# A change to a kernel

A Trainium2 kernel in raw Bass. Each change is traced through the code before it is run; then its result is given, and at the end why.

## The inputs

From the reference program:

~~~python
kernel_name = 'mk_decoder_preln_d1_seqx_r4_104d21'
~~~

The reference program's inputs, by name, type and shape:

~~~text
x: float32 [8, 512, 256]
ctx_1024: float32 [8, 512, 256]
mask_BxSxS2_ik1: int32 [8, 512, 512]
L0_attn_ln_g: float32 [256]
L0_attn_ln_b: float32 [256]
L0_attn_w_qkvb: float32 [256, 1024]
L0_attn_b_qkvb: float32 [1024]
L0_attn_w_out: float32 [256, 256]
L0_attn_b_out: float32 [256]
L0_xattn_gamma: float32 [256]
L0_xattn_beta: float32 [256]
L0_ffn_ln_g: float32 [256]
L0_ffn_ln_b: float32 [256]
L0_ffn_w1: float32 [1024, 256]
L0_ffn_w2: float32 [256, 1024]
~~~

## The kernel

This version passes the check below. Parts that the changes do not touch are left out, as marked.

~~~python
import math
from contextlib import ExitStack
import numpy as np
import concourse.bass as bass
from concourse import mybir
F32 = mybir.dt.float32
BF16 = mybir.dt.bfloat16
I32 = mybir.dt.int32
ALU = mybir.AluOpType
ACT = mybir.ActivationFunctionType
AX = mybir.AxisListType
P = 128
B, S, D = 8, 512, 256
NH, HD = 16, 16
# ... lines 15 to 19 left out
CT = 16
NCK = S // CT
CW = NH * CT
# ... lines 23 to 32 left out
SAMPLES, SAMPLE, SAMPLE_EVERY = (5, 8), (48, 96), (48, 256)
# ... lines 34 to 39 left out
def on_act(u):
    return sum(t not in SCALED_ON_DVE for t in range(u + 1))
# ... lines 42 to 54 stand in the diff
SCALED_ON_POOL = [*range(26), 27]
SCALED_ON_DVE_LAST = [26, 28, 29, 30, 31]
GROUP_OF = [[first <= n < end for first, end in GROUPS].index(True) for n in range(NT)]
def in_pairs(first):
    return {first[q] + k: [4 * q + 2 * k, 4 * q + 2 * k + 1] for q in range(len(first)) for k in range(2)}
# ... lines 60 to 84 left out
class Chain:
    def __init__(self, engine, sem):
        self.engine, self.sem, self.k = engine, sem, 0
    def issue(self, instruction):
        self.k += 1
        instruction.then_inc(self.sem, 1)
        return self.k
    def need(self, place):
        self.engine.wait_ge(self.sem, place)
    def __call__(self, instruction):
        self.need(self.issue(instruction))
    def restart(self):
        self.engine.sem_clear(self.sem)
        self.k = 0
def decoder(nc, x, ctx, mask, ln_g, ln_b, w_qkvb, b_qkvb, w_out, b_out, x_gamma, x_beta,
# ... lines 100 to 105 left out
    with ExitStack() as stack:
        def sb(name, shape, dt=F32):
            return stack.enter_context(nc.sbuf_tensor(name, shape, dt))
        def sem(name):
            return stack.enter_context(nc.semaphore(name))
# ... lines 111 to 113 left out
        ones = sb("ones", [P, P])
# ... lines 115 to 129 left out
        wabs = sb("wabs", [P, 8])
        wsum = sb("wsum", [P, 2])
# ... lines 132 to 142 left out
        def take(n):
            at[0] += n
            assert at[0] <= ARENA
            return arena[:, at[0] - n:at[0]]
        y = arena[:, ARENA - NT * D:ARENA].rearrange("p (n d) -> p n d", n=NT)
        xc = y
        ctx_s = [take(NW * D).rearrange("p (k n) -> p k n", k=NW) for _ in range(2)]
        mask_s = [take(NW * S).bitcast(I32).rearrange("p (w n) -> p w n", w=NW) for _ in range(2)]
# ... lines 151 to 153 left out
        cbuf = take(NH * 48)
        sq = take(CW)
        betas_at = at[0]
        beta = [take(CW) for _ in range(4)]
        attn = [take(NH * P) for _ in range(2)]
        PR = take(1920)
# ... lines 160 to 166 stand in the diff
        sexp = sexp_flat.rearrange("p (h n) -> p h n", h=NH)
        kexp = kexp_flat.rearrange("p (b n) -> p b n", b=NH // 2)
        wq_s = wq_flat.rearrange("p (c n) -> p c n", c=DC)
        bb_s = take(D)
        block16 = take(P)
        nT += [take(D).rearrange("p (c t) -> p c t", c=DC) for _ in range(2)]
        mixed_s = take(D)
        assert at[0] <= ARENA - NT * D, at[0]
        for c0, m0 in ((third, third + NW * D), (betas_at, betas_at + 4 * CW + NH * P)):
# ... lines 176 to 178 left out
        vector_rows = PR[0:6 * DC, 0:P]
# ... lines 180 to 196 left out
        kq = [padded[:, 2 * k + 1, :] for k in range(4)]
# ... lines 198 to 261 left out
        ps = [stack.enter_context(nc.psum_tensor(f"ps{k}", [P, 512], F32)) for k in range(4)]
        psG = stack.enter_context(nc.psum_tensor("psG", [P, 1024], F32))
# ... lines 264 to 269 left out
        (consts, dve, pool_own, tern_ready, tern_T, tern_out, abs_ready, abs_sum,
         stat_ready, biases_ready, factors_ready, rounded, bounded, x_sums) = [sem(n) for n in (
             "consts dve pool_own tern_ready tern_T tern_out abs_ready abs_sum "
             "stat_ready biases_ready factors_ready rounded bounded x_sums").split()]
        w_in, vec_in, vec_T, vec_ready, wo_in, wraw_in, const_in = (
            sem(n) for n in "w_in vec_in vec_T vec_ready wo_in wraw_in const_in".split())
        x_in = [sem(f"x_in{k}") for k in range(len(X_GROUPS))]
        xs_in = [sem(f"xs_in{k}") for k in range(4)]
        (u_done, ut_ready, far_used, pre2, prod1, prod2, sexp_dve, kt_ready, rn_ready, k_ready, c_ready, x_done) = [
            sem(n) for n in ("u_done ut_ready far_used pre2 prod1 prod2 sexp_dve kt_ready rn_ready k_ready c_ready "
                             "x_done").split()]
        (sexp_act, upd_out, ust_ready, kexp_ready, att_out, kraw_ready, oT_ready, dq_ready, beta_ready, nT_ready, qe_ready,
         xn_ready, xr_ready) = [sem(n) for n in (
             "sexp_act upd_out ust_ready kexp_ready att_out kraw_ready oT_ready dq_ready beta_ready nT_ready qe_ready "
             "xn_ready xr_ready").split()]
        (s_mm, uT_mm, g1_mm, g2_mm, ret_mm, rn_T, att_mm, k_mm, q_mm, beta_mm, n_mm, o_mm, w_mm, xn_T) = [
            sem(n) for n in ("s_mm uT_mm g1_mm g2_mm ret_mm rn_T att_mm k_mm q_mm beta_mm n_mm o_mm w_mm "
                             "xn_T").split()]
        att_masked, xb_ready, seeded, half_masked, pool_chain = (sem(n) for n in "att_masked xb_ready seeded half_masked pool_chain".split())
        ctx_in = [sem(f"ctx_in{k}") for k in range(4)]
        (ctx_T, ctxT_ready, q_ready, q_T, qT_ready, logit_mm, logit_ready, prob_ready,
         prob_T, probT_ready, pv_ready, y_ready) = [sem(n) for n in (
             "ctx_T ctxT_ready q_ready q_T qT_ready logit_mm logit_ready prob_ready "
             "prob_T probT_ready pv_ready y_ready").split()]
        (hq_ready, hq_T, hqT_ready, up_mm, act_own, gabs,
         gr_ready, gc_ready, ga_ready, gd_ready, down_mm, out_ready, stored) = [sem(n) for n in (
# ... lines 296 to 302 stand in the diff
         h_ready, h_last, habs_ready, cand_taken) = [sem(n) for n in (
             "means_known squares_known q_known yn_known hn_known hn_ready xbeta_ready y_scaled x2_ready h_scaled "
             "h_ready h_last habs_ready cand_taken").split()]
        found = sem("found")
        part = [sem(f"part{k}") for k in range(2)]
        whole = [sem(f"whole{k}") for k in range(2)]
        slow_part = [sem(f"slow_part{k}") for k in range(2)]
        slow_whole = [sem(f"slow_whole{k}") for k in range(2)]
        slow_own = [sem(f"slow_own{k}") for k in range(2)]
        scale_ready = [sem(f"scale_ready{k}") for k in range(2)]
# ... lines 313 to 329 left out
        def load_x(engine, k, b):
            first, last = X_GROUPS[k]
            rows = x[b:b + 1, first * CT:last * CT, :].rearrange("a (n t) d -> t (a n) d", t=CT)
            engine.dma_start(xc[b * CT:(b + 1) * CT, first:last, :], rows).then_inc(x_in[k], 16)
        @block.sync
        def _(sp):
# ... lines 336 to 351 left out
            for j in range(NCK):
# ... lines 353 to 357 left out
                if j == NCK - 2:
                    sp.wait_ge(ret_mm, NCK)
                    for t, vec in ((xg_s, x_gamma), (xb_s, x_beta), (fg_s, f_g), (fb_s, f_b)):
                        sp.dma_start(t[:, :], everywhere(vec)).then_inc(const_in, 16)
                if j == NCK - 1:
                    sp.wait_ge(u_done, NCK)
# ... lines 364 to 367 left out
            sp.wait_ge(o_mm, NCK)
# ... lines 369 to 379 left out
        def _(pool):
            G = nc.gpsimd
            G.memset(ident[:, :], 0.0).then_inc(pool_own, 1)
            G.memset(block16[:, :], -1.0).then_inc(pool_own, 1)
            G.memset(ones[:, :], 1.0).then_inc(consts, 1)
# ... lines 385 to 416 left out
            def key_norms(m):
                pool.wait_ge(seeded, m + 1)
# ... lines 419 to 424 left out
            def x_added(j):
                pool.wait_ge(mixed_out, j + 1)
# ... lines 427 to 451 left out
            own(G.memset(half, -0.5))
            for m in range(3):
# ... lines 454 to 461 stand in the diff
                    x_added(j - 1)
                if j + 3 < NCK:
                    key_norms(j + 3)
                if j in FACTORS_AT:
                    late_inputs(FACTORS_AT[j])
# ... lines 467 to 471 left out
            x_added(NCK - 1)
# ... lines 473 to 496 left out
            def roots(first, end, root, gain, floor, shift, ready):
# ... lines 498 to 500 left out
                G.tensor_tensor(shift[:, first:end], s1[:, first:end], root[:, first:end], ALU.mult).then_inc(ready, 1)
# ... lines 502 to 535 left out
        def _(act):
# ... lines 537 to 547 left out
            def updates_out(j):
                act.wait_ge(u_done, j + 1)
                act.wait_ge(uT_mm, j)
                A.activation(upd.rearrange("p (h t) -> p h t", t=CT),
                             cbuf.rearrange("p (h s) -> p h s", s=48)[:, :, 0:CT], ACT.Copy).then_inc(upd_out, 1)
# ... lines 553 to 567 left out
            def attention_out(j, r):
# ... lines 569 to 571 left out
                A.activation(attn[j % 2][:, r * 512:(r + 1) * 512], ps[(2, 0)[r % 2]][:, :], ACT.Copy).then_inc(att_out, 1)
            def keys(m):
                act.wait_ge(k_mm, m + 1)
                act.wait_ge(n_mm, m)
                for f in range(DC):
                    A.activation(kq[m % 4][:, f * P:(f + 1) * P], ps[1][:, f * P:(f + 1) * P], ACT.Identity,
                                 bias=bcol[:, DC + f:DC + f + 1])
                    last = A.activation(sq[:, f * P:(f + 1) * P], ps[1][:, f * P:(f + 1) * P], ACT.Square,
                                        bias=bcol[:, DC + f:DC + f + 1])
                last.then_inc(kraw_ready, 1)
            def key_sums_out(m):
# ... lines 583 to 588 stand in the diff
                A.activation(mixed_s, ps[2][:, 0:D], ACT.Copy).then_inc(mixed_out, 1)
            def outputs_turned(j):
                act.wait_ge(o_mm, j + 1)
                act.wait_ge(w_mm, j)
                A.activation(oT.rearrange("p (h t) -> p h t", t=CT),
                             psR[j % 2][:, :].rearrange("p (h k t) -> p h k t", k=2, t=CT)[:, :, 1], ACT.Copy, scale=-1.0).then_inc(oT_ready, 1)
            def queries(m):
                act.wait_ge(q_mm, m + 1)
                for f in range(DC):
                    last = A.activation(kq[m % 4][:, CW + f * P:CW + (f + 1) * P], ps[2][:, f * P:(f + 1) * P], ACT.Identity,
# ... lines 599 to 612 left out
            def queries_by_parity(j):
                act.wait_ge(att_mm, 4 * j)
                act.wait_ge(dq_ready, j + 1)
                for e in range(2):
                    last = A.activation(qe[:, :, e, :], kq[j % 4][:, CW:2 * CW].rearrange("p (f t) -> p f t", f=DC),
                                        ACT.Copy, scale=nparity[:, e:e + 1])
# ... lines 619 to 625 left out
            def residual(j):
                act.wait_ge(xn_ready, j + 1)
# ... lines 628 to 634 stand in the diff
                for i in range(first, first + 3):
                    if x_moments.k >= 2:
                        x_moments.need(x_moments.k - 1)
# ... lines 638 to 643 stand in the diff
                                                 accum_out=rstd[:, i:i + 1]))
            def weights_summed(p):
# ... lines 646 to 649 left out
                A.activation(w1q[:, 0:2, :].rearrange("p c n -> p (c n)"), wraw_piece(p), ACT.Abs,
                             accum_out=wabs[:, p:p + 1]).then_inc(abs_ready, 1)
            def weights_rounded(p):
                act.wait_ge(factors_ready, 1)
                A.activation(wraw_piece(p), wraw_piece(p), ACT.Copy, scale=rgam[:, p // 4:p // 4 + 1],
                             bias=ROUND).then_inc(rounded, 1)
            def weights_ternary(p):
                act.wait_ge(bounded, p + 1)
# ... lines 658 to 666 stand in the diff
                    for p in range(2 * (j - 12), 2 * (j - 12) + 2):
                        weights_rounded(p)
                elif 16 <= j < 20:
                    for p in range(2 * (j - 16), 2 * (j - 16) + 2):
                        weights_ternary(p)
            def weights_turned(q):
                act.wait_ge(tern_T, q + 1)
                if q < 2:
                    A.activation(w1t[:, q, :], ps[q][:, :].bitcast(BF16), ACT.Copy).then_inc(tern_out, 1)
                else:
                    A.activation(flat(w2t[:, 4 * (q - 2):4 * (q - 2) + 4, :]), psT[q - 2].bitcast(BF16), ACT.Copy).then_inc(tern_out, 1)
            def row_sums(i):
# ... lines 679 to 682 left out
                A.activation(scrap[i % 2], xs[:, i, :], ACT.Copy, accum_out=s1[:, i:i + 1]).then_inc(act_own, 1)
            def row_means(w):
                act.wait_ge(act_own, (w + 1) * B)
                A.activation(qs[:, w * B:(w + 1) * B], s1[:, w * B:(w + 1) * B], ACT.Copy, scale=-1.0 / D).then_inc(means_known, 1)
# ... lines 687 to 714 left out
            def context_whole(b, c):
                act.wait_ge(ctx_T, DC * b + c + 1)
                A.activation(ctxT[b][:, c, :], context_bank(b, c), ACT.Copy).then_inc(ctxT_ready, 1)
            def context_piece(b, p):
# ... lines 719 to 721 left out
                A.activation(ctxT[b % 2][:, p // 2, p % 2 * D:p % 2 * D + D], piece_bank, ACT.Copy).then_inc(ctxT_ready, 1)
# ... lines 723 to 740 left out
            def query_turned(n):
# ... lines 742 to 744 left out
                A.activation(flat(nT[n % 2][:, :, :]), query_bank(n), ACT.Copy, scale=-1.0 / math.sqrt(D)).then_inc(qT_ready, 1)
# ... lines 746 to 751 left out
            def probabilities_turned(n):
# ... lines 753 to 755 left out
                A.activation(probT[n % 2], ps[prob_bank(n)][:, :], ACT.Copy).then_inc(probT_ready, 1)
# ... lines 757 to 777 left out
            def exists(i):
                return 0 <= i < NCK
# ... lines 780 to 790 left out
            for m in range(3):
# ... lines 792 to 794 left out
                if m == 0:
                    scaled_by_feature(1)
                    key_sums_out(0)
                else:
                    normed_x(2 * m)
                    key_sums_out(m)
# ... lines 801 to 803 left out
            act.wait_ge(biases_ready, 1)
            act.wait_ge(consts, CONSTS)
# ... lines 806 to 817 stand in the diff
                    scaled_by_feature(j + 3)
                if exists(j) and j < NCK - 1:
# ... lines 820 to 825 stand in the diff
                    context_whole(1, 1)
                    softmax(0)
                if exists(j):
                    early_work(j)
                    early_stats(j)
                    for _ in range(QUERIES_AT.get(j, 0)):
# ... lines 832 to 834 left out
                if exists(m + 2):
                    normed_x(m + 2)
                if exists(j):
                    residual(j)
                    attention_out(j, 2)
                    attention_out(j, 3)
                if exists(j - 1):
# ... lines 842 to 847 stand in the diff
                    act.wait_ge(squares_known, 3 * B)
                    A.activation(scrap[0][:, 0:1], ones[:, 0:1], ACT.Exp)
                if exists(j - 1):
                    mixed_copied(j - 1)
                if j == NCK - 1:
# ... lines 853 to 887 left out
            def quantised(i):
# ... lines 889 to 891 left out
                A.activation(hq[i % 2][:, :], absb[i % 2][:, :], ACT.Copy, bias=-ROUND).then_inc(hq_ready, 1)
            def turned(i):
# ... lines 894 to 896 left out
                A.activation(hqT[i % 2][:, :], psT[i % 2].bitcast(BF16), ACT.Copy).then_inc(hqT_ready, 1)
            def gelu(i, f):
                n = i * FC + f
                act.wait_ge(up_mm, n + 1)
                A.activation(gT[:, n * 512:(n + 1) * 512], ps[n % 3][:, :], ACT.Gelu, scale=deq[:, 0:1]).then_inc(gabs, 1)
# ... lines 902 to 934 left out
        def _(v):
# ... lines 936 to 961 left out
            def input_sums(k):
                n0, n1 = X_GROUPS[k]
                a, b, c, e = (stats[:, n0:n1, i] for i in (1, 4, 2, 5))
                total, apart, squares = columns_of(k, *T[0:3])
                own.need(own.k)
                own.issue(V.tensor_tensor(total, a, b, ALU.add))
                apart_known = own.issue(V.tensor_tensor(apart, a, b, ALU.subtract))
                own.issue(V.tensor_tensor(squares, c, e, ALU.add))
                own.need(apart_known)
                own(V.tensor_tensor(apart, apart, apart, ALU.mult))
                own(V.scalar_tensor_tensor(squares, apart, 0.25 * D, squares, ALU.mult, ALU.add))
# ... lines 973 to 991 left out
            def input_factors(k, total, gain):
# ... lines 993 to 995 left out
                if k == 0:
                    V.scalar_tensor_tensor(rs, rs, 1.0, ones[:, 0:2], ALU.mult, ALU.add).then_inc(stat_ready, 1)
                else:
                    V.tensor_scalar(rs, rs, 1.0, None, ALU.add).then_inc(stat_ready, 1)
                own.need(own.k)
            def input_total(k):
# ... lines 1002 to 1008 stand in the diff
            C16 = cbuf.rearrange("p (h s) -> p h s", s=48)[:, :, 0:CT]
            g2 = G2.rearrange("p (q t s) -> p q t s", t=4, s=4)
            g3 = G3.rearrange("p (q t s) -> p q t s", t=2, s=4)
            def solve(j, between):
                g2h = G2.rearrange("p (h a n) -> p h a n", a=2, n=16)
                g3h = G3.rearrange("p (h a n) -> p h a n", a=4, n=8)
                g4h = G4.rearrange("p (h a) -> p h a", a=8)
                far = psG[:, :].rearrange("p (h t s) -> p h t s", t=8, s=8)
                for t in range(1, CT):
                    if t == 8:
                        v.wait_ge(g1_mm, 2 * (j + 1))
                    if t % 4 == 3:
                        continue
                    if t % 2:
                        own(V.tensor_tensor(red[:, 0:NH], g4h[:, :, t // 2], C16[:, :, t - 1], ALU.mult))
                        own(V.tensor_tensor(C16[:, :, t], C16[:, :, t], red[:, 0:NH], ALU.add))
                    elif t % 4 == 2:
                        a = t // 4
                        part = prod[:, 0:NH * 8].rearrange("p (h t s) -> p h t s", t=2, s=4)
                        own(V.tensor_tensor(part, g3h[:, :, a].rearrange("p h (t s) -> p h t s", s=4),
                                            C16[:, :, 4 * a:4 * a + 4].rearrange("p h (a s) -> p h a s", a=1).broadcast_to([P, NH, 2, 4]),
                                            ALU.mult))
                        last = V.tensor_reduce(C16[:, :, t:t + 2], part, AX.X, ALU.add)
                        if t == CT - 2:
                            last.then_inc(u_done, 1)
                            v.wait_ge(u_done, j + 1)
                        else:
                            own(last)
                    else:
                        n, a = (8, 0) if t == 8 else (4, t // 8)
                        src = far if n == 8 else g2h[:, :, a].rearrange("p h (t s) -> p h t s", s=4)
                        part = prod[:, 0:NH * n * n].rearrange("p (h t s) -> p h t s", t=n, s=n)
                        sums = red[:, 0:NH * n].rearrange("p (h t) -> p h t", t=n)
                        mult = V.tensor_tensor(part, src,
                                               C16[:, :, t - n:t].rearrange("p h (a s) -> p h a s", a=1).broadcast_to([P, NH, n, n]),
                                               ALU.mult)
                        if n == 8:
                            mult.then_inc(far_used, 1)
                            v.wait_ge(far_used, j + 1)
                        else:
                            own(mult)
                        own(V.tensor_reduce(sums, part, AX.X, ALU.add))
                        if n == 8:
                            own(V.tensor_tensor(sums, sums, beta[j % 4].rearrange("p (h t) -> p h t", t=CT)[:, :, 8:16], ALU.mult))
                        own(V.tensor_tensor(C16[:, :, t:t + n], C16[:, :, t:t + n], sums, ALU.add))
                    for work_on, m in between.get(t, ()):
                        work_on(m)
            def keys_normed(m):
                v.wait_ge(rn_T, m + 1)
                if m >= 2:
                    v.wait_ge(seeded, min(m + 2, NCK))
                key = kq[m % 4][:, 0:CW]
                V.tensor_tensor(key, key, turned_norms_bank(m), ALU.mult).then_inc(k_ready, 1)
            def updates_turned(j):
                v.wait_ge(s_mm, j)
                for half in range(2):
                    V.transpose(utm[:, half * CW:(half + 1) * CW],
                                cbuf.rearrange("p (b s) -> p b s", s=96)[:, 4 * half:4 * half + 4, 0:64]).then_inc(ut_ready, 1)
            def over_s(ap, n):
                return ap.rearrange("p q (t a) -> p q t a", a=1).broadcast_to([P, ap.shape[1], ap.shape[2], n])
            def over_t(ap, n):
                return ap.rearrange("p q (a s) -> p q a s", a=1).broadcast_to([P, ap.shape[1], n, ap.shape[2]])
            def scale_near(m):
                v.wait_ge(g2_mm, m + 1)
                v.wait_ge(beta_ready, m + 1)
                bt = beta[m % 4]
                V.tensor_tensor(g2, psG[:, 0:512].rearrange("p (q t s) -> p q t s", t=4, s=4),
# ... lines 1076 to 1081 stand in the diff
                                bt.rearrange("p (q t) -> p q t", t=4)[:, :, 3], ALU.mult).then_inc(pre2, 1)
            def fold_near(m):
                v.wait_ge(pre2, m + 1)
                own.need(own.k)
                folded = red[:, 0:2 * NH * 4].rearrange("p (q s) -> p q s", s=2)
# ... lines 1087 to 1107 stand in the diff
                for r in range(2):
                    rows = slice(32 * r, 32 * r + 32)
                    last = V.tensor_tensor(sexp[rows, :, 32 * r:32 * r + 32], psS[rows, :].rearrange("p (h n) -> p h n", n=32),
                                           block16[rows, 32 * r:32 * r + 32].rearrange("p (a n) -> p a n", a=1).broadcast_to([32, NH, 32]),
                                           ALU.mult)
                last.then_inc(sexp_dve, 1)
            def keys_turned(m):
                v.wait_ge(kexp_ready, m)
                V.transpose(kt, kq[m % 4][:, 0:CW]).then_inc(kt_ready, 1)
# ... lines 1117 to 1186 left out
            def exists(i):
                return 0 <= i < NCK
# ... lines 1189 to 1198 left out
            V.tensor_copy(columns[:, :], ps[2][:, 0:6 * DC]).then_inc(vec_ready, 1)
# ... lines 1200 to 1202 left out
            for e in range(2):
                own(V.tensor_reduce(parity[:, e:e + 1], heads_of[:, e], AX.XY, ALU.add))
# ... lines 1205 to 1207 left out
            input_sums(1)
# ... lines 1209 to 1212 left out
            keys_normed(0)
            near_products(0)
# ... lines 1215 to 1225 stand in the diff
                    updates_turned(j)
                if j == NCK:
                    masked(0)
                    masked(1)
                    least(0)
                    masked(2)
# ... lines 1232 to 1247 stand in the diff
            v.wait_ge(const_in, 64)
            for n in range(STEPS):
# ... lines 1250 to 1306 left out
            def narrowed(k, n_cand, hi, lo):
                values, n_kept = cand[:, 0:n_cand], n_cand // KEPT * 8
                c_f = c_i[:, :].bitcast(F32)
                for s in range(SAMPLES[k]):
                    first = s * SAMPLE_EVERY[k]
                    done = own.issue(V.max(ranks[:, 8 * s:8 * s + 8], cand[:, first:first + SAMPLE[k]]))
                own.need(done)
                V.tensor_reduce(acc2[:, 0:1], ranks[:, 0:8 * SAMPLES[k]].rearrange("p (s e) -> p s e", e=8)[:, :, 7:8],
                                AX.XY, ALU.add).then_inc(part[k], 1)
# ... lines 1316 to 1386 left out
            def in_last_block(k, kept_k):
# ... lines 1388 to 1399 left out
                V.tensor_reduce(row3[0:1, 0:2], at_place, AX.X, ALU.max).then_inc(part[k], 1)
# ... lines 1401 to 1403 left out
            def at_found(k, kept_k, hi, lo):
# ... lines 1405 to 1408 left out
                V.tensor_reduce(tops[:, 0:1], cand2[:, 0:n_kept], AX.X, ALU.max).then_inc(part[k], 1)
# ... lines 1410 to 1510 left out
        @block.tensor
        def _(pe):
            M = nc.tensor
            def ternary_sums():
                pe.wait_ge(abs_ready, 8)
                pe.wait_ge(kraw_ready, 15)
                M.matmul(ps[1][:, 32:40], ones[:, :], wabs[:, :], start=True, stop=True).then_inc(abs_sum, 1)
            def weights_turned(q):
                if q == 0:
                    pe.wait_ge(tern_ready, 8)
                for r in range(8):
                    if q < 2:
                        bank, block = ps[q][:, :], w1q[:, r, q * P:(q + 1) * P]
                    else:
                        bank, block = psT[q - 2], w2q[:, r % 2, (4 * (q - 2) + r // 2) * P:(4 * (q - 2) + r // 2 + 1) * P]
                    last = M.transpose(bank.bitcast(BF16)[:, r * P:(r + 1) * P], block, ident_b[:, :])
# ... lines 1527 to 1535 left out
            def updates_turned(j):
                pe.wait_ge(upd_out, j + 1)
                pe.wait_ge(att_out, 4 * (j + 1))
                pe.wait_ge(beta_ready, min(j + 4, NCK))
                pe.wait_ge(nT_ready, min(j + 5, NCK))
                for f in range(DC):
                    last = M.transpose(ps[0][:, f * P:(f + 1) * P], upd[:, f * P:(f + 1) * P], ident[:, :])
                last.then_inc(uT_mm, 1)
            def near_gram(m):
                pe.wait_ge(prod2, m + 1)
                if m >= 1:
                    pe.wait_ge(far_used, m)
                M.matmul(psG[:, 0:512], block16[:, :], PR[:, 1024:1536], start=True, stop=True)
                M.matmul(psG[:, 512:896], block16[:, :], PR[:, 1536:1920], start=True, stop=True).then_inc(g2_mm, 1)
# ... lines 1550 to 1556 stand in the diff
                pe.wait_ge(sexp_act, m)
                pe.wait_ge(k_ready, m + 1)
                pe.wait_ge(dq_ready, m + 1)
                first = 2 * (m % 4)
                rows = padded[:, first:first + 3, :].rearrange("p z (k h t) -> p h z k t", k=2, t=CT)
                into = psR[m % 2][:, :].rearrange("p (h k t) -> p h k t", k=2, t=CT)
                for h in range(NH):
                    a, b = 1 if h == 0 else 0, 2 if h == NH - 1 else 3
                    last = M.matmul(into[:, h - 1 + a:h - 1 + b], sexp[:, h, :], rows[:, h, a:b],
                                    start=False, stop=True, skip_group_check=True)
                last.then_inc(ret_mm, 1)
            def norms_turned(m):
                pe.wait_ge(rn_ready, m + 1)
                pe.wait_ge(k_ready, m)
# ... lines 1571 to 1575 left out
            def attention(j, r):
                if r == 0:
                    pe.wait_ge(qe_ready, j + 1)
                    if j >= 1:
                        pe.wait_ge(mixed_out, j - 1)
# ... lines 1581 to 1589 left out
            def project(out, m, s, sem):
                for f in range(DC):
                    first = s * D + f * P
# ... lines 1593 to 1595 left out
                last.then_inc(sem, 1)
# ... lines 1597 to 1602 left out
            def keys(m):
                pe.wait_ge(seeded, m)
                project(ps[1], m, 1, k_mm)
            def values(m):
                into = psR[m % 2][:, :].rearrange("p (f b k t) -> p f k b t", f=DC, k=2, t=CT)
                for f in range(DC):
                    first = 2 * D + f * P
# ... lines 1610 to 1614 left out
            def key_sums(m):
                pe.wait_ge(kraw_ready, m + 1)
                pick = block16[:, :].rearrange("p (h d) -> p h d", d=HD)[:, :, 0]
                for f in range(DC):
                    last = M.matmul(ps[1][:, f * B:(f + 1) * B], sq[:, f * P:(f + 1) * P], pick, start=True, stop=True)
                last.then_inc(n_mm, 1)
# ... lines 1621 to 1633 left out
            def mixed(j, m):
                if m < NCK:
                    pe.wait_ge(dq_ready, m + 1)
                else:
                    pe.wait_ge(att_out, min(4 * (j + 2), 4 * NCK))
                pe.wait_ge(oT_ready, j + 1)
                pe.wait_ge(mixed_out, j)
# ... lines 1641 to 1649 left out
            def context_whole(b, c):
                pe.wait_ge(ctx_in[b], 32)
                if b == 0:
                    pe.wait_ge(far_used, NCK)
                else:
                    pe.wait_ge(mixed_out, NCK - 1)
# ... lines 1656 to 1678 left out
            def logits(n):
# ... lines 1680 to 1682 left out
                if n == 0:
                    pe.wait_ge(k_ready, NCK)
                elif n == 2:
                    pe.wait_ge(ust_ready, NCK)
# ... lines 1687 to 1691 left out
            def probabilities(n):
                pe.wait_ge(prob_ready, n + 1)
                if n == 1:
                    pe.wait_ge(mixed_out, NCK)
# ... lines 1696 to 1712 left out
            def exists(i):
                return 0 <= i < NCK
# ... lines 1715 to 1719 left out
            M.transpose(ps[2][:, 0:6 * DC], vector_rows, ident[0:6 * DC, 0:6 * DC]).then_inc(vec_T, 1)
# ... lines 1721 to 1739 left out
            key_sums(2)
# ... lines 1741 to 1743 left out
            for j in range(NCK + 1):
                m = j + 3
                if exists(j - 1):
                    if j - 1 < NCK - 1:
                        state(j - 1)
                if j >= 1 and exists(j + 3):
                    turn(j + 3)
                if j >= 2 and exists(j):
# ... lines 1752 to 1763 stand in the diff
                    context_whole(1, 0)
                    context_whole(1, 1)
                    pe.wait_ge(ctxT_ready, 4)
                if exists(j):
# ... lines 1768 to 1771 left out
                if exists(j - 1):
                    outputs(j - 1)
                if exists(j):
                    attention(j, 2)
                    attention(j, 3)
                if exists(j + 2) and j >= 1:
                    norms_turned(j + 2)
                if exists(m):
# ... lines 1780 to 1782 left out
                        norms_turned(2)
                    pe.wait_ge(att_out, 4 * j + 4)
                elif exists(j + 1):
                    pe.wait_ge(att_out, 4 * j + 3)
                    kept_busy(ps[2], 4)
                if exists(j + 1):
                    near_gram(j + 1)
                if j < NCK <= m:
                    pe.wait_ge(att_out, 4 * j + 4)
                    kept_busy(ps[0], 7)
                if exists(m):
                    betas(m)
                    if j == 0:
                        values(1)
                    keys(m)
                if exists(j - 1):
                    mixed(j - 1, m)
                if j == 11:
                    ternary_sums()
                if j == NCK - 1:
                    context_whole(0, 0)
                    context_whole(0, 1)
                    query(0)
                    query(1)
# ... lines 1807 to 1822 left out
            def combine(part_s, whole_s):
                with pe.Fori(0, BITS + 1) as r:
                    pe.wait_ge(part_s, r + 1)
                    M.matmul(psX[:, 0:1], ones[:, :], acc2[:, 0:1], start=True, stop=True).then_inc(whole_s, 1)
# ... lines 1827 to 1831 left out
                M.matmul(psX[:, 0:2], ones[0:1, :], row2b[0:1, :], start=True, stop=True).then_inc(whole_s, 1)
            def quantile(k):
                pe.wait_ge(part[k], 1)
                M.matmul(psX[:, 0:1], ones[:, :], acc2[:, 0:1], start=True, stop=True).then_inc(whole[k], 1)
                pe.wait_ge(part[k], 1 + EDGES)
                M.matmul(psX[:, 0:EDGES], ones[:, :], counts, start=True, stop=True).then_inc(whole[k], 1)
                for r in range(ROUNDS[k]):
                    pe.wait_ge(part[k], 4 + EDGES + 3 * r)
                    M.matmul(psX[:, 0:3], ones_b, shares[:, 0:3], start=True, stop=True).then_inc(whole[k], 1)
# ... lines 1841 to 1848 left out
                M.matmul(psX[:, 0:len(columns)], ones[0:1, :], row3[0:1, 0:len(columns)], start=True, stop=True).then_inc(whole[k], 1)
# ... lines 1850 to 1856 left out
            def turned(i):
# ... lines 1858 to 1860 left out
                bank = psT[i % 2].bitcast(BF16)
# ... lines 1862 to 1874 left out
            def up_by_token(i, f):
# ... lines 1876 to 1878 left out
                for c in range(DC):
                    first = c * 512 + r * P
# ... lines 1881 to 1898 left out
            for n in range(NT):
# ... lines 1900 to 1904 left out
                for f in range(FC):
                    first = f * 512 + r * P
# ... lines 1907 to 1924 left out
~~~

## The check

Each version is built for the chip and then run in the instruction-level simulator with its race detector on. The run must end, and the outputs must be finite and agree with the reference within bounds. A version can fail by a data race, a semaphore race, a deadlock, NaN or inf, wrong values, a read of memory that it has not written, or a refusal by the build. The simulator fills memory that was never written with NaN and refuses most reads of bytes that still belong to an earlier tile.

## Change 1, to the kernel above

~~~diff
--- before.py
+++ after.py
@@ -42,13 +42,13 @@
 X_GROUPS = [(0, 2), (2, 8), (8, 14), (14, NCK)]
 MOMENT_SLOTS = 8
 STAT_GROUPS = [(0, 2), (2, 8), (8, 14), (14, 20), (20, 26), (26, NCK)]
-FACTORS_AT = {2: 2, 4: 3, 6: 4, 8: 5}
+FACTORS_AT = {1: 2, 3: 3, 5: 4, 7: 5}
 ORDER = [(0, 0), (0, 1), (0, 2), (1, 0), (1, 1), (1, 2), (0, 3), (1, 3)] + [(b, w) for b in range(2, B) for w in range(NW)]
 PIECES = [0, 2] + [4 * b - 4 for b in range(2, B + 1)]
 LAST = [max(n for n in range(NT) if ORDER[n][0] == b) for b in range(B)]
 EARLY = [n for n in range(NT) if ORDER[n][1] < 2]
 LATE = [n for n in range(NT) if ORDER[n][1] >= 2]
-QUERIES_AT = {20: 2, 21: 2, 22: 2, 23: 2, 27: 1, 28: 1, 29: 2, 30: 4}
+QUERIES_AT = {20: 2, 21: 2, 22: 2, 23: 2, 28: 2, 29: 2, 30: 4}
 ROW_NORMS_AT = {18: 0, 26: 1, 30: 2}
 GROUPS = [(4 * q, 4 * q + 4) for q in range(7)] + [(28, 30), (30, 32)]
 ADDED_ON_POOL = range(26)
@@ -160,7 +160,7 @@
         third = at[0]
         G2, G3, G4 = take(512), take(512), take(128)
         prod = take(1024)
-        take(1024)
+        PF = [PR[:, 0:1024], take(1024)]
         red = take(128)
         assert at[0] - third >= NW * (D + S)
         sexp_flat, kexp_flat, wq_flat = take(NH * P), take(NH // 2 * P), take(DC * 4 * D)
@@ -296,7 +296,7 @@
              "hq_ready hq_T hqT_ready up_mm act_own gabs "
              "gr_ready gc_ready ga_ready gd_ready down_mm out_ready stored").split()]
         yn_ready, hr_ready, hs_ready, tok_mm, picked, cand_ready = [sem(n) for n in "yn_ready hr_ready hs_ready tok_mm picked cand_ready".split()]
-        mixed_out = sem("mixed_out")
+        mixed_out, key_copied = sem("mixed_out"), sem("key_copied")
         last_known, q_early, att_moments, hid_moments, last_moments, xbeta_late = [
             sem(n) for n in "last_known q_early att_moments hid_moments last_moments xbeta_late".split()]
         (means_known, squares_known, q_known, yn_known, hn_known, hn_ready, xbeta_ready, y_scaled, x2_ready, h_scaled,
@@ -454,8 +454,8 @@
                 key_norms(m)
             pool.wait_ge(wo_in, 32)
             for j in range(NCK):
+                pool.wait_ge(u_done, j + 1)
                 mask_attention(j)
-                pool.wait_ge(u_done, j + 1)
                 pool.wait_ge(xr_ready, j + 1)
                 G.tensor_tensor(xc[:, j, :], xc[:, j, :], bb_s, ALU.add).then_inc(xb_ready, 1)
                 if j >= 1:
@@ -583,6 +583,9 @@
                 act.wait_ge(n_mm, m + 1)
                 act.wait_ge(rn_ready, m)
                 A.activation(nrm[0], ps[1][:, 0:NH], ACT.Copy, scale=-1.0).then_inc(seeded, 1)
+            def key_copied_out(m):
+                act.wait_ge(k_ready, m + 1)
+                A.activation(ps[1][:, CW:2 * CW], kq[m % 4][:, 0:CW], ACT.Copy).then_inc(key_copied, 1)
             def mixed_copied(j):
                 act.wait_ge(w_mm, j + 1)
                 act.wait_ge(x_done, j)
@@ -628,7 +631,7 @@
                 A.activation(xc[:, j, :], xc[:, j, :], ACT.Identity,
                              bias=shift1[:, j:j + 1], scale=rstd[:, j:j + 1]).then_inc(xr_ready, 1)
             x_moments = Chain(act, x_sums)
-            def input_moments(k):
+            def input_sums(k):
                 first = 8 + 3 * k
                 if k in (0, 2):
                     act.wait_ge(x_in[2 + k // 2], 16 * B)
@@ -638,6 +641,8 @@
                     done = x_moments.issue(A.activation(scrap[i % 2], xc[:, i, :], ACT.Copy, accum_out=mean[:, i:i + 1]))
                 x_moments.need(done)
                 x_moments(A.activation(mean[:, first:first + 3], mean[:, first:first + 3], ACT.Copy, scale=-1.0 / D))
+            def input_squares(k):
+                first = 8 + 3 * k
                 for i in range(first, first + 3):
                     x_moments.need(x_moments.k - 1)
                     x_moments.issue(A.activation(scrap[i % 2], xc[:, i, :], ACT.Square, bias=mean[:, i:i + 1],
@@ -658,9 +663,9 @@
                 A.activation(flat((w1q, w2q)[p // 4][:, :, :])[:, p % 4 * 512:p % 4 * 512 + 512], wraw_piece(p), ACT.Copy,
                              bias=-ROUND).then_inc(tern_ready, 1)
             def early_work(j):
-                if j < MOMENT_SLOTS:
-                    input_moments(j)
-                elif j < MOMENT_SLOTS + 2:
+                if 1 <= j < MOMENT_SLOTS:
+                    input_sums(j)
+                elif MOMENT_SLOTS <= j < MOMENT_SLOTS + 2:
                     for p in range(4 * (j - MOMENT_SLOTS), 4 * (j - MOMENT_SLOTS) + 4):
                         weights_summed(p)
                 elif 12 <= j < 16:
@@ -806,12 +811,12 @@
             early_tiles = iter(range(2 * B))
             for j in range(NCK + 1):
                 m = j + 3
+                if j >= 1 and exists(j + 1):
+                    key_copied_out(j + 1)
                 if j >= 1 and exists(j):
                     state(j)
                 if exists(j - 1):
                     updates_out(j - 1)
-                if j >= 1 and exists(j + 2):
-                    key_sums_out(j + 2)
                 if exists(j):
                     queries_by_parity(j)
                 if j >= 1 and exists(j + 3):
@@ -820,6 +825,8 @@
                     keys_spread(j)
                 if exists(j - 1):
                     updates_turned(j - 1)
+                if j >= 1 and exists(j + 2):
+                    key_sums_out(j + 2)
                 if j == NCK:
                     query_turned(2)
                     context_whole(1, 0)
@@ -842,6 +849,10 @@
                     outputs_turned(j - 1)
                 if exists(m):
                     queries(m)
+                    if j == 0:
+                        input_sums(0)
+                    if j < MOMENT_SLOTS:
+                        input_squares(j)
                     betas(m)
                     keys(m)
                 if m == NCK:
@@ -1002,7 +1013,6 @@
                 return columns_of(k, T[0])[0]
             def ternary_factors():
                 v.wait_ge(abs_sum, 1)
-                v.wait_ge(seeded, 15)
                 own(V.tensor_reduce(wsum[:, :], ps[1][:, 32:40].rearrange("p (k n) -> p k n", k=2), AX.X, ALU.add))
                 own(V.tensor_scalar(gam[:, :], wsum[:, :], 1.0 / (FF * D), 1e-5, ALU.mult, ALU.add))
                 V.reciprocal(rgam[:, :], gam[:, :]).then_inc(factors_ready, 1)
@@ -1076,6 +1086,8 @@
                                 over_s(bt.rearrange("p (q t) -> p q t", t=8)[:, :, 4:8], 4), ALU.mult)
                 V.tensor_tensor(g3[:, :, :, 0:2], psG[:, 512:768].rearrange("p (q t s) -> p q t s", t=2, s=2),
                                 over_s(bt.rearrange("p (q t) -> p q t", t=4)[:, :, 2:4], 2), ALU.mult)
+            def scale_pairs(m):
+                bt = beta[m % 4]
                 own.issue(V.tensor_tensor(G4, psG[:, 768:896], bt.rearrange("p (q t) -> p q t", t=2)[:, :, 1], ALU.mult))
                 odd = "p (q a) -> p q a"
                 V.tensor_tensor(g3[:, :, 1, 2], psG[:, 768:896].rearrange(odd, a=2)[:, :, 1],
@@ -1087,21 +1099,28 @@
                 own(V.tensor_tensor(folded, g3[:, :, 0, 0:2],
                                     G4.rearrange("p (q a b) -> p q a b", a=2, b=1)[:, :, 1].broadcast_to([P, NH * 4, 2]), ALU.mult))
                 own.issue(V.tensor_tensor(g3[:, :, 1, 0:2], g3[:, :, 1, 0:2], folded, ALU.add))
+            def later_keys(m, t):
+                bank = kq[m % 4][:, 0:CW] if m < 2 else ps[1][:, CW:2 * CW]
+                return bank.rearrange("p (q t) -> p q t", t=t)
             def far_products(m):
                 v.wait_ge(k_ready, m + 1)
-                v.wait_ge(g1_mm, 2 * m)
+                if m >= 2:
+                    v.wait_ge(g1_mm, 2 * (m - 1))
+                    v.wait_ge(key_copied, m - 1)
                 key = kq[m % 4][:, 0:CW].rearrange("p (q t) -> p q t", t=16)
-                V.tensor_tensor(PR[:, 0:1024].rearrange("p (q t s) -> p q t s", t=8, s=8),
-                                over_s(key[:, :, 8:16], 8), over_t(key[:, :, 0:8], 8), ALU.mult).then_inc(prod1, 1)
+                V.tensor_tensor(PF[m % 2].rearrange("p (q t s) -> p q t s", t=8, s=8),
+                                over_s(later_keys(m, 16)[:, :, 8:16], 8), over_t(key[:, :, 0:8], 8), ALU.mult).then_inc(prod1, 1)
             def near_products(m):
                 v.wait_ge(g2_mm, m)
                 v.wait_ge(k_ready, m + 1)
+                if m >= 2:
+                    v.wait_ge(key_copied, m - 1)
                 for n, first in ((4, 1024), (2, 1536)):
                     key = kq[m % 4][:, 0:CW].rearrange("p (q t) -> p q t", t=2 * n)
                     V.tensor_tensor(PR[:, first:first + 16 * 8 * n].rearrange("p (q t s) -> p q t s", t=n, s=n),
-                                    over_s(key[:, :, n:2 * n], n), over_t(key[:, :, 0:n], n), ALU.mult)
+                                    over_s(later_keys(m, 2 * n)[:, :, n:2 * n], n), over_t(key[:, :, 0:n], n), ALU.mult)
                 key = kq[m % 4][:, 0:CW].rearrange("p (q t) -> p q t", t=2)
-                V.tensor_tensor(PR[:, 1792:1920], key[:, :, 1], key[:, :, 0], ALU.mult).then_inc(prod2, 1)
+                V.tensor_tensor(PR[:, 1792:1920], later_keys(m, 2)[:, :, 1], key[:, :, 0], ALU.mult).then_inc(prod2, 1)
             def state(j):
                 v.wait_ge(s_mm, j)
                 v.wait_ge(ret_mm, j)
@@ -1215,11 +1234,12 @@
             far_products(0)
             keys_turned(0)
             scale_near(0)
+            scale_pairs(0)
             fold_near(0)
             start_chunk(0)
             for j in range(NCK + 1):
                 if j == 0:
-                    solve(0, {4: ((keys_normed, 1),), 8: ((near_products, 1),)})
+                    solve(0, {4: ((keys_normed, 1), (far_products, 1)), 8: ((near_products, 1),)})
                 elif exists(j):
                     solve(j, {})
                 if exists(j) and j < NCK - 1:
@@ -1232,16 +1252,19 @@
                     least(1)
                 if exists(j + 1) and j + 1 < NCK - 1:
                     keys_turned(j + 1)
+                if exists(j + 2):
+                    keys_normed(j + 2)
                 if exists(j + 1):
                     scale_near(j + 1)
                     state(j + 1)
+                    scale_pairs(j + 1)
+                if exists(j + 2):
+                    far_products(j + 2)
+                    if j == 11:
+                        ternary_factors()
+                    near_products(j + 2)
+                if exists(j + 1):
                     fold_near(j + 1)
-                    far_products(j + 1)
-                if j == 11:
-                    ternary_factors()
-                if exists(j + 2):
-                    keys_normed(j + 2)
-                    near_products(j + 2)
                 if exists(j + 1):
                     start_chunk(j + 1)
             own.restart()
@@ -1550,7 +1573,7 @@
             def far_gram(m, f):
                 pe.wait_ge(prod1, m + 1)
                 pe.wait_ge(pre2, m + 1)
-                M.matmul(psG[:, f * 512:(f + 1) * 512], block16[:, :], PR[:, f * 512:(f + 1) * 512],
+                M.matmul(psG[:, f * 512:(f + 1) * 512], block16[:, :], PF[m % 2][:, f * 512:(f + 1) * 512],
                          start=True, stop=True).then_inc(g1_mm, 1)
             def retrieval(m):
                 pe.wait_ge(sexp_dve, m)
@@ -1752,12 +1775,13 @@
                     pe.wait_ge(oT_ready, j - 1)
                     pe.wait_ge(c_ready, j - 1)
                     values(j)
-                if j >= 1 and exists(j + 2):
-                    key_sums(j + 2)
                 if j >= 1 and exists(j):
                     retrieval(j)
                 if exists(j - 1):
                     updates_turned(j - 1)
+                if j >= 1 and exists(j + 2):
+                    pe.wait_ge(prod2, j + 2)
+                    key_sums(j + 2)
                 if j == NCK:
                     logits(1)
                     query(2)
~~~

### Trace

1. Hunks, in order.
- FACTORS_AT moves one slot earlier. QUERIES_AT moves one query from 27 to 28.
- PF double-buffers the far products: PR[:, 0:1024] and the arena piece that was already taken.
- New semaphore key_copied.
- Pool: the `u_done` wait goes ahead of mask_attention.
- ACT: new key_copied_out writes ps[1][:, 256:512]. input_moments splits into input_sums and input_squares. key_sums_out(j + 2) moves later in the trip, and key_copied_out(j + 1) opens the trip.
- DVE: ternary_factors loses `v.wait_ge(seeded, 15)`. scale_near splits off scale_pairs. far_products and near_products read ps[1] for m >= 2. The loop is reordered: keys_normed(j + 2) goes ahead of scale_near(j + 1), and far_products runs two chunks ahead.
- PE: far_gram reads PF. key_sums(j + 2) moves after updates_turned(j - 1) and gains `pe.wait_ge(prod2, j + 2)`.

2. QUERIES_AT. Before: 8 + 1 + 1 + 2 + 4 = 16. After: 8 + 2 + 2 + 4 = 16. The printed `iter(range(2 * B))` has 16 entries, so the count is preserved.

3. PF. `take(1024)` stood there already, so the arena does not grow. far_products(m) waits `g1_mm, 2 * (m - 1)`, which covers far_gram of chunks 0 to m-2. The last reader of PF[m % 2] is chunk m-2, so slot reuse is closed by that wait. For m < 2 both slots are fresh as PF slots. PF[0] aliases vector_rows, whose transpose is read back through vec_T before DVE copies the columns.

4. Moments. The order on ACT is sums(0), squares(0), sums(1), squares(1), and so on. Each sums ends with `x_moments(A.activation(mean...))`, which waits for its own completion, so the means have landed before the first Square reads them as bias. Each k adds 3 + 1 + 3 = 7 increments, the same total as before. Group 2 covers rows 8 to 13, complete after k = 1, within ACT trip 1; Pool asks for it in trip 1, after key_norms(4). That call needs seeded 5, which ACT posts only in trip 2. Hence the earlier factors add no new circular wait. The body of late_inputs is left out.

5. solve(j) waits printed `g1_mm`, `far_used`, `u_done` and its own chain, none of which names a Pool mask. The places where half_masked and att_masked are waited on are left out, so this one is settled only as far as the printed lines go.

6. Operand legality of the ps[1] reads. In far_products one input, later_keys, is PSUM and the other, key, is SBUF. The Trainium skill's PSUM page allows a VectorE instruction only one tensor input from PSUM, and exactly one is used here. near_products has the same form. The operands are legal.

7. Counts of key_copied. key_copied_out(j + 1) runs for j >= 1, so the first call is m = 2 and posts 1. far_products(2) waits m - 1 = 1, and chunk 31 waits 30. The counts agree.

8. Is the bank ps[1] protected? DVE reads columns 256:512 while PE writes columns 0:16 for key sums, and the same PSUM page makes any two engines in one bank and quadrant a collision. The new wait `prod2, j + 2` holds key_sums(j + 2) until near_products(j + 1) has finished reading. That guard makes key_sums(3), in PE trip 1, depend on prod2 >= 3, that is, on near_products(2). What near_products(2) needs must therefore be followed.

9. near_products(2) stands in DVE trip j = 0, behind keys_normed(2) on the same in-order queue. The printed body, which no hunk touches, is:
`v.wait_ge(rn_T, m + 1)`, then `if m >= 2: v.wait_ge(seeded, min(m + 2, NCK))`.
With m = 2 and NCK = 32 the second wait is seeded >= 4.

10. Who posts seeded? key_sums_out posts one per call. The ACT prologue `for m in range(3)` calls it with 0, 1 and 2, so seeded = 3. The fourth is key_sums_out(3), in ACT trip j = 1, since `if j >= 1 and exists(j + 2)` skips trip 0. No other printed line increments seeded, and the use `pool.wait_ge(seeded, m + 1)` fits one per chunk.

11. What stands ahead of key_sums_out(3) in ACT trip 1? Its first act is key_copied_out(2), with `act.wait_ge(k_ready, m + 1)`, so k_ready >= 3. k_ready is posted by keys_normed. keys_normed(0) came before the loop and keys_normed(1) inside solve(0) at t = 4, giving 2. The third comes from keys_normed(2).
So keys_normed(2) on DVE waits for seeded 4. Seeded 4 lies behind key_copied_out(2) on ACT, which waits for k_ready 3, which only keys_normed(2) posts. The circle is closed.

12. A second cycle exists without the ACT copy. key_sums_out(3) waits `n_mm, m + 1` = 4, posted by key_sums(3), which waits prod2 >= 3, hence near_products(2), hence keys_normed(2), hence seeded 4. Neither depends on timing.

13. Could the older order have had the same circle? There key_sums_out(3) in ACT trip 1 sat behind state(1) and updates_out(0), and key_sums(3) had no prod2 wait. scale_near(1) and state(1) on DVE came before keys_normed(2). Seeded 4 was reachable without k_ready 3, so the wait was satisfiable.

14. Another new edge: state(1) on DVE now also sits behind keys_normed(2), so anything ACT or PE needs from it in trip 1 stalls too. The removed `seeded, 15` wait in ternary_factors would have been another circle, by step 12's path through prod2, and keys_normed(13), in trip 11, already asks for min(15, 32) = 15. The matching wait inside keys_normed remains.

15. Weighing. The remaining changes close or rest on left-out lines. The circle between keys_normed(2), key_copied_out(2) and key_sums_out(3) is certain on every schedule and is met in the first loop trips, before any output is stored. The forecast is that DVE, ACT and PE stop waiting on one another and the run never ends.

Verdict before the run: it deadlocks (chance of passing: 3 in 100).

### Result

The version deadlocked.

~~~text
DeadlockException: Deadlock detected!
simulate(): machine quiescent with 13 timeline(s) still parked — deadlock:
  Core 0: ACT waits for DVE, DVE waits for ACT.
  The program has branches, so an instruction said to be still to come may never run.
  Core 0: ACT is stuck at I-1669 (Activation, kernel.py:588): k_ready (Sem138) is 2 and must be >= 3. DVE I-4869 (TensorTensor, kernel.py:1071) would add 1, but DVE is stuck at it; 29 more instructions would add to it.
  Core 0: DVE is stuck at I-4869 (TensorTensor, kernel.py:1071): seeded (Sem170) is 3 and must be >= 4. ACT I-1697 (Activation, kernel.py:585) would add 1, but comes 21 instructions after I-1669, where ACT is stuck; 28 more instructions would add to i
~~~

## Trying a fix

Steps 9 to 11 found it: DVE parks at line 1071, seeded 3 of 4; ACT at 588, k_ready 2 of 3. The message's end is cut. keys_normed needs the earlier kraw_ready count, which leaves ternary_sums needing key_copied 12, for bank ps[1] likely holds the norms.

~~~diff
--- before.py
+++ after.py
@@ -1067,5 +1067,5 @@
                 v.wait_ge(rn_T, m + 1)
                 if m >= 2:
-                    v.wait_ge(seeded, min(m + 2, NCK))
+                    v.wait_ge(kraw_ready, min(m + 2, NCK))
                 key = kq[m % 4][:, 0:CW]
                 V.tensor_tensor(key, key, turned_norms_bank(m), ALU.mult).then_inc(k_ready, 1)
@@ -1538,4 +1538,5 @@
                 pe.wait_ge(abs_ready, 8)
                 pe.wait_ge(kraw_ready, 15)
+                pe.wait_ge(key_copied, 12)
                 M.matmul(ps[1][:, 32:40], ones[:, :], wabs[:, :], start=True, stop=True).then_inc(abs_sum, 1)
             def weights_turned(q):
~~~

kraw_ready 4 comes from keys(3) in ACT trip 0, ahead of key_copied_out(2), so the circle opens. The later key_sums stays behind prod2. key_copied 12 needs keys_normed(13), whose printed needs precede ternary_sums; far_products(13) follows state(12), which waits for PE's next state. The risks are left-out waits in ACT trip 11 and other bank users that the deadlock hid. Passing is more likely than not. Chance of passing: 77 in 100.

The patched version passed the check.

The run confirms that `kraw_ready` opens the circle and that the run now ends with right outputs; the patched version was not run on a chip. This cures the fault and keeps the copy and the reordering. The `key_copied` wait was not tested alone. It puts `ternary_sums` after `key_copied_out(13)`, and both write bank ps[1]; with `kraw_ready` in place of `seeded`, no other printed wait orders the two. That it also keeps `ternary_sums` off a read of the norms is a guess, since the norms bank is left out. DVE could instead wait for `abs_sum` before `keys_normed(13)`, untested.

## Why change 1 failed

A wait placed ahead of a producer on an in-order queue may not depend on that producer's later post. Before the change, `key_sums_out(j + 2)` had neither the copy nor the `prod2` wait ahead of it, directly or through PE, so its post stayed reachable. The rule comes from the code. A chip would hang as well (not run); the Trainium skill's page on debugging hangs lists unsatisfiable semaphore waits as a cause.

The trace in hindsight. The forecast was right and by the reported cause. Steps 9 to 11 decided it, and their counts hold.

Step 12's second circle is real in the code, but the message names only ACT and DVE. The patched version keeps the `prod2` wait, and that circle is broken too, since `keys_normed(2)` no longer waits for `seeded`. Step 14's claim about the removed wait holds, through `prod2`: seeded 15 needs `key_sums(14)`, which needs `near_products(13)`, placed after `ternary_factors`.

Step 8 looks at key sums in bank ps[1] and leaves out `ternary_sums`, which writes columns 32:40 of the same bank. In the failing version `key_copied_out(13)` could not overtake that write: it needs `k_ready` 14, so `keys_normed(13)`, so `seeded` 15, so `key_sums(14)`, which follows `ternary_sums` on PE. The patch takes that `seeded` wait away, and its `key_copied` wait orders the two writes the other way round.

Step 5 rests on left-out mask waits, step 4 on the left-out body of late_inputs, and step 13 on ACT's left-out state. The failing run did not test them. The patched run passed with those hunks in place, so none of them brings a fault that the check can find.

To carry over. When a new wait or copy is put ahead of an old producer on one engine, take each semaphore that producer posts and check that nothing the new wait depends on, directly or through other engines, needs a count that the producer has still to post.
